# Loading of tile 0's transposed activations in column-block pieces, with the landing counts of the activation-tile semaphores

A Trainium2 kernel in raw Bass, reviewed for correctness before it was run.

## The reference

~~~python
import numpy as np
import jax
import jax.numpy as jnp
def _softmax(x, axis=-1):
    return jax.nn.softmax(x, axis=axis)
def _gelu(x):
    return jax.nn.gelu(x, approximate=True)
def _silu(x):
    return jax.nn.silu(x)
def _sigmoid(x):
    return jax.nn.sigmoid(x)
def _layernorm(x, axis=-1, eps=1e-05):
    m = jnp.mean(x, axis=axis, keepdims=True)
    v = jnp.var(x, axis=axis, keepdims=True)
    return (x - m) / jnp.sqrt(v + eps)
def _scatter_add(tgt, idx, src, axis=0):
    return tgt.at[idx].add(src)
def _segment_sum(src, seg, n):
    return jax.ops.segment_sum(src, seg, n)
kernel_name = 'mk_cond_resid_d4_seqx_r8_13f0e5'
def setup_inputs(seed: int=0):
    np.random.seed(seed)
    _w = jnp.asarray
    def _rec_inputs():
        import jax
        import jax.numpy as jnp
        _rk = jax.random.key(seed)
        x = 7.22e-05 + 1 * jax.random.normal(jax.random.fold_in(_rk, 1), (64, 32, 512), jnp.float32)
        _lenS = 32 - jax.random.randint(jax.random.fold_in(_rk, 7), (64,), 0, max(1, 32 // 4) + 1, jnp.int32)
        _lenS2 = 32 - jax.random.randint(jax.random.fold_in(_rk, 8), (64,), 0, max(1, 32 // 4) + 1, jnp.int32)
        itok_B_2_6 = jax.random.randint(jax.random.fold_in(_rk, 11), (64,), 2, 7, jnp.int32)
        itok_B_0_15 = jax.random.randint(jax.random.fold_in(_rk, 12), (64,), 0, 16, jnp.int32)
        itok_B_0_7 = jax.random.randint(jax.random.fold_in(_rk, 13), (64,), 0, 8, jnp.int32)
        return (x, itok_B_2_6, itok_B_0_15, itok_B_0_7)
    x, itok_B_2_6, itok_B_0_15, itok_B_0_7 = _rec_inputs()
    def _L0_cond_setup():
        import jax, jax.numpy as jnp
        import numpy as np
        B, N, H, F = (4, 64, 512, 1376)
        L, R, RANK = (1, 16, 16)
        SCALE = 0.5
        key = jax.random.key(seed)
        ks = jax.random.split(key, 12)
        nrm = lambda k, shape, fan: jax.random.normal(k, shape, jnp.float32) * fan ** (-0.5)
        inp = {'x': jax.random.normal(ks[0], (B, N, H), jnp.float32), 'W_gate': nrm(ks[1], (F, H), H), 'W_up': nrm(ks[2], (F, H), H), 'W_down': nrm(ks[3], (H, F), F), 'A_gate': nrm(ks[4], (L, R, RANK, H), H), 'B_gate': nrm(ks[5], (L, R, F, RANK), RANK), 'A_up': nrm(ks[6], (L, R, RANK, H), H), 'B_up': nrm(ks[7], (L, R, F, RANK), RANK), 'A_down': nrm(ks[8], (L, R, RANK, F), F), 'B_down': nrm(ks[9], (L, R, H, RANK), RANK), 'lora_indices': jax.random.randint(ks[10], (B,), 0, R), 'layer_idx': 0}
        return inp
    _L0_cond_all = _L0_cond_setup()
    _L0_cond_in = {k: v for k, v in _L0_cond_all.items() if k in ('W_gate', 'W_up', 'W_down', 'A_gate', 'B_gate', 'A_up', 'B_up', 'A_down', 'B_down')}
    del _L0_cond_all
    def _L1_cond_setup():
        import jax, jax.numpy as jnp
        import numpy as np
        B, C, T = (64, 32, 512)
        S, D = (16, 32)
        key = jax.random.key(seed)
        k1, k2, k3 = jax.random.split(key, 3)
        x = jax.random.normal(k1, (B, C, T), dtype=jnp.float32)
        condition = jax.random.randint(k2, (B,), 0, S, dtype=jnp.int64)
        bound = float(np.sqrt(6.0 / C))
        weights = jax.random.uniform(k3, (S, C, D), dtype=jnp.float32, minval=-bound, maxval=bound)
        return {'x': x, 'condition': condition, 'weights': weights}
    _L1_cond_all = _L1_cond_setup()
    _L1_cond_in = {k: v for k, v in _L1_cond_all.items() if k in ('weights',)}
    del _L1_cond_all
    def _L2_cond_setup():
        import jax, jax.numpy as jnp
        import numpy as np
        TOP_K = 2
        LANG_BIAS = 5.0
        SCALING = 32.0 / 16.0
        LANGUAGE_PAD_ID = -1
        key = jax.random.key(seed)
        ks = jax.random.split(key, 6)
        B, T, D, O, E, R = (4, 256, 512, 512, 8, 16)
        x = jax.random.normal(ks[0], (B, T, D), dtype=jnp.float32)
        language_ids = jax.random.randint(ks[1], (B,), 0, E).astype(jnp.int64)
        W = jax.random.normal(ks[2], (O, D), dtype=jnp.float32) * (1.0 / np.sqrt(D))
        Wr = jax.random.normal(ks[3], (E, D), dtype=jnp.float32) * (1.0 / np.sqrt(D))
        A = jax.random.normal(ks[4], (E, R, D), dtype=jnp.float32) * (1.0 / np.sqrt(D))
        Bm = jax.random.normal(ks[5], (O, R), dtype=jnp.float32) * 0.0
        Bm = jnp.broadcast_to(Bm, (E, O, R)) + jax.random.normal(ks[5], (E, O, R), dtype=jnp.float32) * 0.02
        return {'x': x, 'language_ids': language_ids, 'W': W, 'Wr': Wr, 'A': A, 'B': Bm}
    _L2_cond_all = _L2_cond_setup()
    _L2_cond_in = {k: v for k, v in _L2_cond_all.items() if k in ('W', 'Wr', 'A', 'B')}
    del _L2_cond_all
    def _L3_cond_setup():
        import jax, jax.numpy as jnp
        import numpy as np
        NUM_CONDITIONS = 16
        IN_CH = 32
        OUT_CH = 32
        B = 64
        T = 512
        key = jax.random.key(seed)
        k_x, k_w, k_c = jax.random.split(key, 3)
        x = jax.random.normal(k_x, (B, IN_CH, T), dtype=jnp.float32)
        bound = float(np.sqrt(6.0 / IN_CH))
        weights = jax.random.uniform(k_w, (NUM_CONDITIONS, IN_CH, OUT_CH), dtype=jnp.float32, minval=-bound, maxval=bound)
        condition = jax.random.randint(k_c, (B,), 0, NUM_CONDITIONS, dtype=jnp.int64)
        return {'x': x, 'weights': weights, 'condition': condition}
    _L3_cond_all = _L3_cond_setup()
    _L3_cond_in = {k: v for k, v in _L3_cond_all.items() if k in ('weights',)}
    del _L3_cond_all
    return {'x': x, 'itok_B_2_6': itok_B_2_6, 'itok_B_0_15': itok_B_0_15, 'itok_B_0_7': itok_B_0_7, 'L0_cond_W_gate': _L0_cond_in['W_gate'], 'L0_cond_W_up': _L0_cond_in['W_up'], 'L0_cond_W_down': _L0_cond_in['W_down'], 'L0_cond_A_gate': _L0_cond_in['A_gate'], 'L0_cond_B_gate': _L0_cond_in['B_gate'], 'L0_cond_A_up': _L0_cond_in['A_up'], 'L0_cond_B_up': _L0_cond_in['B_up'], 'L0_cond_A_down': _L0_cond_in['A_down'], 'L0_cond_B_down': _L0_cond_in['B_down'], 'L1_cond_weights': _L1_cond_in['weights'], 'L2_cond_W': _L2_cond_in['W'], 'L2_cond_Wr': _L2_cond_in['Wr'], 'L2_cond_A': _L2_cond_in['A'], 'L2_cond_B': _L2_cond_in['B'], 'L3_cond_weights': _L3_cond_in['weights']}
def reference(x, itok_B_2_6, itok_B_0_15, itok_B_0_7, L0_cond_W_gate, L0_cond_W_up, L0_cond_W_down, L0_cond_A_gate, L0_cond_B_gate, L0_cond_A_up, L0_cond_B_up, L0_cond_A_down, L0_cond_B_down, L1_cond_weights, L2_cond_W, L2_cond_Wr, L2_cond_A, L2_cond_B, L3_cond_weights):
    import jax
    import jax.numpy as jnp
    def _L0_cond_ref(x, W_gate, W_up, W_down, A_gate, B_gate, A_up, B_up, A_down, B_down, lora_indices, layer_idx):
        import jax, jax.numpy as jnp
        import numpy as np
        B, N, H, F = (4, 64, 512, 1376)
        L, R, RANK = (1, 16, 16)
        SCALE = 0.5
        def lora_add(base, inp, A, B):
            Ab = A[layer_idx][lora_indices]
            Bb = B[layer_idx][lora_indices]
            t = jnp.einsum('bri,bni->bnr', Ab, inp)
            return base + jnp.einsum('bor,bnr->bno', Bb, t) * SCALE
        gate = lora_add(jnp.einsum('bnh,fh->bnf', x, W_gate), x, A_gate, B_gate)
        up = lora_add(jnp.einsum('bnh,fh->bnf', x, W_up), x, A_up, B_up)
        act = jax.nn.silu(gate) * up
        down = lora_add(jnp.einsum('bnf,hf->bnh', act, W_down), act, A_down, B_down)
        return down
    def _L1_cond_ref(x, condition, weights):
        import jax, jax.numpy as jnp
        import numpy as np
        B, C, T = (64, 32, 512)
        S, D = (16, 32)
        W = weights[condition]
        return jnp.einsum('bct,bcd->bdt', x, W)
    def _L2_cond_ref(x, language_ids, W, Wr, A, B):
        import jax, jax.numpy as jnp
        import numpy as np
        TOP_K = 2
        LANG_BIAS = 5.0
        SCALING = 32.0 / 16.0
        LANGUAGE_PAD_ID = -1
        base = jnp.einsum('btd,od->bto', x, W)
        E = Wr.shape[0]
        logits = jnp.einsum('btd,ed->bte', x.astype(jnp.float32), Wr.astype(jnp.float32))
        expert_targets = language_ids
        valid = expert_targets >= 0
        tgt = jnp.where(valid, expert_targets, 0)
        bias = jax.nn.one_hot(tgt, E, dtype=logits.dtype) * LANG_BIAS
        bias = jnp.where(valid[:, None], bias, 0.0)
        logits = logits + bias[:, None, :]
        topw, topi = jax.lax.top_k(logits, TOP_K)
        weights = jax.nn.softmax(topw, axis=-1)
        gates = jnp.sum(jax.nn.one_hot(topi, E, dtype=weights.dtype) * weights[..., None], axis=-2)
        gates = gates.astype(x.dtype)
        h = jnp.einsum('btd,erd->bter', x, A)
        lora_out = jnp.einsum('bter,bte,eor->bto', h, gates, B)
        return base + SCALING * lora_out
    def _L3_cond_ref(x, weights, condition):
        import jax, jax.numpy as jnp
        import numpy as np
        NUM_CONDITIONS = 16
        IN_CH = 32
        OUT_CH = 32
        B = 64
        T = 512
        W = weights[condition]
        return jnp.einsum('bct,bcd->bdt', x, W)
    x = x + _L0_cond_ref(x, L0_cond_W_gate, L0_cond_W_up, L0_cond_W_down, L0_cond_A_gate, L0_cond_B_gate, L0_cond_A_up, L0_cond_B_up, L0_cond_A_down, L0_cond_B_down, itok_B_2_6, 0)
    x = x + _L1_cond_ref(x, itok_B_0_15, L1_cond_weights)
    x = x + _L2_cond_ref(x, itok_B_0_7, L2_cond_W, L2_cond_Wr, L2_cond_A, L2_cond_B)
    x = x + _L3_cond_ref(x, L3_cond_weights, itok_B_0_15)
    return x
_drawn_inputs = setup_inputs
def setup_inputs(seed=0):
    import zlib
    import numpy as np
    out = dict(_drawn_inputs(seed))
    spreads = {}
    factors = {}
    for name, (base, spread) in spreads.items():
        noise = np.random.default_rng([zlib.crc32(name.encode()), seed]).standard_normal(out[name].shape)
        drawn = base * np.exp(spread * noise) if base else spread * noise
        out[name] = jnp.asarray(drawn.astype(out[name].dtype))
    for name, factor in factors.items():
        out[name] = (out[name] * factor).astype(out[name].dtype)
    return out
~~~

## The kernel before

This version passed the check below.

Parts that the change does not touch are left out, as marked.

~~~python
from contextlib import ExitStack
import numpy as np
import concourse.bass as bass
from concourse import mybir
F32 = mybir.dt.float32
F32R = mybir.dt.float32r
I32 = mybir.dt.int32
U32 = mybir.dt.uint32
ALU = mybir.AluOpType
ACT = mybir.ActivationFunctionType
AX_X = mybir.AxisListType.X
P = 128
BATCHES, CH, H = 64, 32, 512
F = 1376
RANK = 16
ADAPTERS = 16
CONDS = 16
EXPERTS = 8
LORA_SCALE = 0.5
LANG_BIAS = 5.0
SCALING = 2.0
ROWS = BATCHES * CH
HC = H // P
NT = ROWS // P
TB = P // CH
TR = TB * RANK
FC = -(-F // P)
CHUNKS = [(1024, F), (0, 512), (512, 1024)]
NC = len(CHUNKS)
STEPS = NT * NC
AW = 2 * TR
GATE0 = CHUNKS[0][1] - CHUNKS[0][0]
GATE0_PITCH = AW + GATE0 + AW
HALF = H // 2
AD_HALF = TR // 2
D_COLS = HALF + AD_HALF
A_GU = HC * 2 * RANK
A_WORDS = A_GU + FC * RANK
W13_FIRST = 8
BD = 8
H_HALF = EXPERTS * RANK // 2
# ... lines 42 to 49 left out
CONST_COLS = {}
# ... lines 51 to 66 left out
CONSTS = const_array()
ORDER = [(0, 0), (0, 1), (1, 0), (0, 2), (1, 1), (1, 2)] + [(i, n) for i in range(2, NT) for n in range(NC)]
FREE = 6
MOVED = range(4, STEPS - 3)
MOVED_X2 = 3
PLAIN = NT - 3
# ... lines 73 to 83 left out
def gu_done(i):
    return step_of(i, NC - 1) + 1
def x_pieces(i):
    return [(0, HC // 2), (HC // 2, HC)] if i == 0 else [(0, HC)]
def wgu_items(n, m):
# ... lines 89 to 94 left out
def plain_loads(s):
# ... lines 96 to 100 left out
    i, n = ORDER[s]
    return [("x", i + 1, 0)] if n == 0 and 2 <= i < NT - 1 else []
def a_items(i, part=None):
    return [("a", i, b, part) for b in range(TB)]
def gathers(s):
# ... lines 106 to 115 left out
    if s + 1 < STEPS:
        out.append(("b", s + 1))
    if n < 2 and i + 1 < NT:
        out += a_items(i + 1)[n * TB // 2:(n + 1) * TB // 2]
    if n == 0 and i >= 3:
        out.append(("bd", i - 1))
    if 0 <= s - W13_FIRST < NT:
# ... lines 123 to 150 left out
NO_SPLIT = ("gate", "tm", "tc", "tdm", "x1")
EARLY_T = 2
def bass_conditioned_residual_chain(nc, x_t, x_rows, it_cond, it_lang, wgu, wd, a_all, a_gu, a_d, b_d,
# ... lines 154 to 157 left out
    with ExitStack() as ctx:
        def sb(name, shape, dt=F32, stack=ctx):
            return stack.enter_context(nc.sbuf_tensor(name, [P, *shape], dt))
        def ps(name, shape, stack=ctx):
            return stack.enter_context(nc.psum_tensor(name, [P, *shape], F32))
        def sb_raw(name, shape, stack=ctx):
            with nc.sbuf_tensor(name + "_raw", [P, *shape], F32) as raw:
                pass
            return sb(name, shape, F32R, stack), raw
        def sem(name):
            return ctx.enter_context(nc.semaphore(name))
# ... lines 169 to 176 left out
        x_scratch = nc.dram_tensor("x_after_l0", [ROWS, H], F32, kind="Internal").ap()
        x2_scratch = nc.dram_tensor("x2_blocks", [2, P, H], F32, kind="Internal").ap()
        act_scratch = nc.dram_tensor("act_blocks", [2, P, H], F32, kind="Internal").ap()
        bd_scratch = nc.dram_tensor("bd13", [NT, P, 4 * P], F32, kind="Internal").ap()
# ... lines 181 to 193 left out
        xt1, xt1_raw = sb_raw("xt1", [2, HC, P], mem_a)
        xt, xt_raw = (xt0, xt1), (xt0_raw, xt1_raw)
        wd_sb, wd_raw = sb_raw("wd_sb", [FC, 2, 2, AD_HALF + HALF + AD_HALF], mem_a)
        act = sb("act", [2, H], F32, mem_a)
        with nc.sbuf_tensor("a_raw1", [P, TB, A_WORDS], F32) as a_raw1:
# ... lines 199 to 212 left out
        mem_a.close()
        banks_a = ExitStack()
        gu_ps = {i: [ps(f"gu_ps{i}_{m}", [H], banks_a) for m in range(2)] for i in (1, 0)}
        down_ps = ps("down_ps", [2, H], banks_a)
        act_t = ps("act_t", [HC, P], banks_a)
        t_ps = ps("t_ps", [EARLY_T, 2, P], banks_a)
        banks_a.close()
        x1 = sb("x1", [2, H])
        route = sb("route", [2, 64])
        w2ra_hl, w2ra_raw = sb_raw("w2ra_hl", [2, HC, L2_COLS])
        x2 = sb("x2", [3, H])
        lang5 = sb("lang5", [NT, EXPERTS])
        order = sb("order", [2, EXPERTS], U32)
        bd13_hl = sb("bd13_hl", [BD, 2, 2, P], F32R)
        x1_hl = sb("x1_hl", [2, 2, H], F32R)
        b2_hl, b2_raw = sb_raw("b2_hl", [2, H])
        hg = sb("hg", [2, P])
        hgt_hl = sb("hgt_hl", [2, 2, P], F32R)
        x2t_hl = sb("x2t_hl", [2, 2, HC, P], F32R)
        x3 = sb("x3", [3, H])
        x3_hl = sb("x3_hl", [2, 2, H], F32R)
        y = sb("y", [2, H])
        x2_blk = sb("x2_blk", [2, H])
        x2_landed = sb("x2_landed", [2, H])
        l1_ps = ps("l1_ps", [H])
        x2t_ps = ps("x2t_ps", [HC, P])
        l2_ps = [ps(f"l2_ps{i}", [2, H]) for i in range(2)]
        hgt_ps = ps("hgt_ps", [H])
        l3_ps = ps("l3_ps", [H])
        def pieces(t):
            return [(0, H)] if t < NT - 1 else [(0, HALF), (HALF, H)]
        def l3_of(t, n):
            a, b = pieces(t)[n]
            return (l3_ps if t < NT - 1 else (l1_ps, hgt_ps)[n])[:, a:b]
        def y_of(t):
            return y[:, t % 2, :] if t < NT - 1 else x1[:, t % 2, :]
        def halves(v, a, b):
            return v[:, a:b].rearrange("p (j n) -> p j n", n=HALF)
        def moved_x2(t):
            return sum(k % 2 == t % 2 for k in range(MOVED_X2, t + 1))
        def by_piece(v):
            return v.rearrange("p (b j r) -> p j b r", b=TB, j=HC)
        def x3_count(t, n=0):
            return (s_x3, 1) if t == PLAIN else (s_x3b, t - PLAIN + n)
        def base_of(t, a, b):
            return l2_ps[t % 2][:, a // HALF:b // HALF, 0:HALF]
        def logits_of(t):
            at = L2_WIDTH[0]
            return l2_ps[t % 2][:, 1, at:at + EXPERTS]
        def h_of(t):
            return l2_ps[t % 2][:, :, HALF:HALF + H_HALF].rearrange("p j (e r) -> p j e r", r=RANK)
        s_const = sem("s_const")
        s_ident = sem("s_ident")
        s_const2 = sem("s_const2")
        s_warm = sem("s_warm")
        s_idx = sem("s_idx")
        s_wgu_in = [[[sem(f"s_wgu_in{n}_{m}_{c}") for c in range(HC)] for m in range(2)] for n in range(NC)]
        s_wd_in = [sem(f"s_wd_in{f}") for f in range(FC)]
        s_xt_in = [sem(f"s_xt_in{i}") for i in range(2)]
        s_a_in = sem("s_a_in")
        s_a0_in = [sem(f"s_a0_in{part}") for part in range(2)]
        s_a1_in = sem("s_a1_in")
        s_b_in = [sem(f"s_b_in{i}") for i in range(2)]
        s_bd_in = sem("s_bd_in")
        s_xin = [sem(f"s_xin{i}") for i in range(2)]
        s_xout = [sem(f"s_xout{i}") for i in range(2)]
        s_tx = sem("s_tx")
        s_tm = sem("s_tm")
        s_turn = sem("s_turn")
        s_tt = sem("s_tt")
        s_tc = sem("s_tc")
        s_gu = sem("s_gu")
        s_silu = sem("s_silu")
        s_mul = sem("s_mul")
        s_actt = sem("s_actt")
        s_blocks = sem("s_blocks")
        s_aout = sem("s_aout")
        s_ain = sem("s_ain")
        s_hi = sem("s_hi")
        s_lo = sem("s_lo")
        s_d = sem("s_d")
        s_tdm = sem("s_tdm")
        s_dl = sem("s_dl")
        s_x1 = sem("s_x1")
        s_w = [sem(f"s_w{c}") for c in range(HC + 1)]
        s_w13 = [sem(f"s_w13_{i}") for i in range(2)]
        s_bdout = sem("s_bdout")
        s_bdin = [sem(f"s_bdin{i}") for i in range(BD)]
        s_x1in = [sem(f"s_x1in{i}") for i in range(2)]
        s_unit = sem("s_unit")
        s_wunit = sem("s_wunit")
        s_whi = sem("s_whi")
        s_wlo = sem("s_wlo")
        s_lang = sem("s_lang")
        s_bd = sem("s_bd")
        s_bdhi = sem("s_bdhi")
        s_bdlo = sem("s_bdlo")
        s_x1hi = sem("s_x1hi")
        s_x1lo = sem("s_x1lo")
        s_l1 = sem("s_l1")
        s_x2 = sem("s_x2")
        s_x2out = [sem(f"s_x2out{i}") for i in range(2)]
        s_x2in = [sem(f"s_x2in{i}") for i in range(2)]
        s_x2t = sem("s_x2t")
        s_x2thi = sem("s_x2thi")
        s_x2tlo = sem("s_x2tlo")
        s_logits = sem("s_logits")
        s_base = sem("s_base")
        s_dve = sem("s_dve")
        s_gap = sem("s_gap")
        s_exp = sem("s_exp")
        s_hg = sem("s_hg")
        s_hgt = sem("s_hgt")
        s_hgthi = sem("s_hgthi")
        s_hgtlo = sem("s_hgtlo")
        s_l2 = sem("s_l2")
        s_x3 = sem("s_x3")
        s_x3b = sem("s_x3b")
        s_x3hi = sem("s_x3hi")
        s_x3lo = sem("s_x3lo")
        s_l3 = sem("s_l3")
        s_y = sem("s_y")
        s_y2 = sem("s_y2")
        s_out = [sem(f"s_out{i}") for i in range(2)]
        def wgu_parts(n, m, c):
            if n == 0 and m == 0:
                own = slice(AW, AW + GATE0)
                return wg0_raw[:, 1, c, own], wg0_sb[:, 0, c, own], wg0_sb[:, 1, c, own]
            if n == 0:
                return wu0_raw[:, 1, c, :], wu0_sb[:, 0, c, :], wu0_sb[:, 1, c, :]
            w, raw = ((w1_sb, w1_raw), (w2_sb, w2_raw))[n - 1]
            return raw[:, m, 1, c, :], w[:, m, 0, c, :], w[:, m, 1, c, :]
        def gate_moving(i, n, c):
            if n or i < 2:
                return wgu_parts(n, 0, c)[1:]
            at = i % 2 * AW
            return [wg0_sb[:, part, c, at:at + AW + GATE0] for part in range(2)]
        def a_slot(i):
            return slice(0, AW) if i % 2 == 0 else slice(AW + GATE0, GATE0_PITCH)
        def bank(s, m):
            return gu_ps[slot(s)][m][:] if slot(s) < 2 else down_ps[:, m, :]
        def gate_of(s):
            i, n = ORDER[s]
            at = AW if n == 0 and i % 2 == 0 else 0
            return bank(s, 0)[:, at:at + width(n)]
        def up_of(s):
            return bank(s, 1)[:, 0:width(ORDER[s][1])]
        def t_of(i):
            at = 0 if i % 2 == 0 else GATE0
            return bank(step_of(i, 0), 0)[:, at:at + AW]
        def act_of(s):
            w = width(ORDER[s][1])
            if s in MOVED:
                return act[:, 1, 0:w]
            return act[:, slot(s), 0:w] if slot(s) < 2 else x_res[:, 1, 0:w]
        act_blk = act[:, 0, :]
        def landed_act(n):
            return by_piece(x_res[:, 1, :])[:, 0:n, :, :]
        def moved(d):
            return d - MOVED[0] + 1
        def act_in(d):
            return s_ain, 16 * HC * moved(d)
        def act_part(d, part):
            return act_hl[:, d % 2, part, 0:len(pieces_of(d % NC)), :].rearrange("p j (b r) -> p j b r", b=TB)
        def base_cols(i):
            at = (1 - i % 2) * AD_HALF
            return down_ps[:, :, at:at + HALF]
        def masked_t():
            return t_m[:].rearrange("p (m b r) -> p m b r", m=2, r=RANK)
        def masked_td():
            return t_m[:, 0:TR].rearrange("p (b r) -> p b r", r=RANK)
        def td_of(i):
            at = i % 2 * HALF
            return down_ps[:, :, at:at + AD_HALF]
        def parts(job):
            kind = job[0]
            if kind == "wgu":
                return wgu_parts(*job[1:])
            if kind == "wd":
                f = job[1]
                k, w = cw(f), slice(AD_HALF, AD_HALF + HALF)
                return wd_raw[0:k, f, 1, :, w], wd_sb[0:k, f, 0, :, w], wd_sb[0:k, f, 1, :, w]
            if kind == "x":
                _, i, h = job
                hc = slice(*x_pieces(i)[h])
                return xt_raw[i % 2][:, 1, hc, :], xt[i % 2][:, 0, hc, :], xt[i % 2][:, 1, hc, :]
            if kind == "b":
                k, w = job[1] % 2, 2 * width(ORDER[job[1]][1])
                return b_raw[:, k, 1, 0:w], b_sel[:, k, 0, 0:w], b_sel[:, k, 1, 0:w]
            if kind == "bd":
                return bd_hl_raw[:, 1, :], bd_hl[:, 0, :], bd_hl[:, 1, :]
            raise ValueError(kind)
        def landing(it):
            kind = it[0]
            if kind == "wgu":
                c = it[3] - it[3] % 2 if it[1:3] == (0, 1) else it[3]
                return s_wgu_in[it[1]][it[2]][c], 16
            if kind == "wd":
                return s_wd_in[it[1]], 16
            if kind == "x":
                return s_xt_in[it[1] % 2], 16 * (it[1] // 2 + 1)
            if kind == "b":
                return s_b_in[it[1] % 2], 16 * (it[1] // 2 + 1)
            if kind == "bd":
                return s_bd_in, 16 * (it[1] + 1)
            raise ValueError(kind)
        def a_of(job):
            kind, i = job
            raw = a_raw1 if i == 1 else a_raw
            if kind == "at":
                return [(raw[:, :, 0:A_GU].rearrange("p b (c w) -> p c b w", c=HC),
                         *[wg0_sb[:, part, :, a_slot(i)].rearrange("p c (b w) -> p c b w", b=TB)
                           for part in range(2)])]
            out = []
            for half in range(2):
                first = half * TB // 2
                cols = slice(0, AD_HALF) if i % 2 == 0 else slice(AD_HALF + HALF, 2 * AD_HALF + HALF)
                out.append((raw[:, first:first + TB // 2, A_GU:].rearrange("p b (c r) -> p c b r", r=RANK),
                            *[wd_sb[:, :, part, half, cols].rearrange("p c (b r) -> p c b r", r=RANK)
                              for part in range(2)]))
            return out
        def w2_parts(n):
            if n < HC:
                return w2ra_raw[:, 1, n, :], w2ra_hl[:, 0, n, :], w2ra_hl[:, 1, n, :]
            return b2_raw[:, 1, :], b2_hl[:, 0, :], b2_hl[:, 1, :]
        def s_lo_of(job):
            return split_no[job]
        def chunk_done(n):
            return STEPS - NC + n + 1
        block = ctx.enter_context(nc.Block())
        @block.sync
        def _(sp):
            def store_tile(i):
                sp.wait_ge(s_x1, i + 1)
                sp.dma_start(x_scratch[i * P:(i + 1) * P, :], x_res[:, 0, :]).then_inc(s_xout[i % 2], 16)
            def load(it):
                kind = it[0]
                dst = parts(it)[0]
                if kind == "wgu":
                    _, n, m, c = it
                    at = 2 * HC * CHUNKS_AT[n] + (m * HC + c) * width(n)
                    src = wgu[:, at:at + width(n)]
                    if (n, m) == (0, 1):
                        if c % 2:
                            return
                        dst = wu0_raw[:, 1, c:c + 2, :]
                        src = wgu[:, at:at + 2 * width(n)].rearrange("p (c n) -> p c n", n=width(n))
                elif kind == "wd":
                    src = wd[it[1] * P:it[1] * P + cw(it[1]), :].rearrange("p (j n) -> p j n", n=HALF)
                else:
                    _, i, h = it
                    if i >= 2:
                        sp.wait_ge(s_gu, gu_done(i - 2))
                    if h:
                        return
                    dst = xt_raw[i % 2][:, 1, :, :]
                    src = x_t[:, i, :].rearrange("p (c n) -> p c n", n=P)
                sp.dma_start(dst, src).then_inc(landing(it)[0], 16)
            def load_tile(t):
                sp.wait_ge(s_xout[t % 2], 16 * (t // 2 + 1))
                if t >= 2:
                    sp.wait_ge(s_x1lo, t - 1)
                sp.dma_start(x1[:, t % 2, :], x_scratch[t * P:(t + 1) * P, :]).then_inc(s_x1in[t % 2], 16)
            def store_bd(t):
                sp.wait_ge(s_bdlo, t + 1)
                sp.dma_start(bd_scratch[t, :, :], bd_hl13[:].bitcast(F32).rearrange("p a m n -> p (a m n)")).then_inc(s_bdout, 16)
            def load_bd(t):
                sp.wait_ge(s_bdout, 16 * (t + 1))
                if t >= BD:
                    sp.wait_ge(s_l3, t - BD + 1)
                sp.dma_start(bd13_hl[:, t % BD, :, :, :].bitcast(F32).rearrange("p a m n -> p (a m n)"),
                             bd_scratch[t, :, :]).then_inc(s_bdin[t % BD], 16)
            def move_act(d):
                sp.wait_ge(s_blocks, moved(d))
                sp.dma_start(act_scratch[d % 2, :, :], act_blk).then_inc(s_aout, 16)
                if d - 1 in MOVED:
                    sp.wait_ge(s_lo, s_lo_of(("act", d - 1)))
                else:
                    sp.wait_ge(s_actt, pe_transposed(down_no(2)))
                sp.wait_ge(s_aout, 16 * moved(d))
                for j in range(HC):
                    sp.dma_start(x_res[j * CH:(j + 1) * CH, 1, :].rearrange("f (b n) -> f b n", b=TB),
                                 act_scratch[d % 2, :, j * P:(j + 1) * P].rearrange("(b f) n -> f b n", b=TB)
                                 ).then_inc(s_ain, 16)
            for s in range(-1, STEPS):
                for it in plain_loads(s):
                    if it == ("wgu", 1, 1, 0):
                        sp.dma_start(ident_sb[:], unit).then_inc(s_ident, 16)
                    if it == wd_items(1)[0]:
                        sp.wait_ge(*landing(("b", 3)))
                    load(it)
                if s == 0:
                    sp.dma_start(itok[:, 0, :], it_cond.partition_broadcast(P)).then_inc(s_const2, 16)
                    sp.dma_start(itok[:, 1, :], it_lang.partition_broadcast(P)).then_inc(s_const2, 16)
                if s == STEPS - 3:
                    sp.wait_ge(s_lo, s_lo_of(("adt", NT - 1)))
                    load_tile(0)
                    load_tile(1)
                if s == STEPS - 2:
                    sp.wait_ge(s_gu, chunk_done(0))
                    for c in range(HC):
                        sp.dma_start(w2_parts(c)[0], w2ra_t[c * P:(c + 1) * P, :]).then_inc(s_w[c], 16)
                    for t in range(3):
                        load_bd(t)
                if s == STEPS - 1:
                    sp.wait_ge(s_gu, chunk_done(1))
                    sp.dma_start(w2_parts(HC)[0], b2).then_inc(s_w[HC], 16)
                    for t in range(3, BD):
                        load_bd(t)
                if s == 4:
                    sp.dma_start(x_res[:, 0, :], x_rows[0:P, :]).then_inc(s_xin[0], 16)
                if s - 1 in MOVED:
                    move_act(s - 1)
                if s == 5:
                    store_tile(0)
                    sp.wait_ge(s_xout[0], 16)
                    sp.dma_start(x_res[:, 0, :], x_rows[P:2 * P, :]).then_inc(s_xin[1], 16)
                if 0 <= s - W13_FIRST - 2 < NT:
                    store_bd(s - W13_FIRST - 2)
                if s >= FREE:
                    i, n = ORDER[s]
                    if n == 2:
                        store_tile(i - 1)
                        sp.wait_ge(s_xout[(i - 1) % 2], 16 * ((i - 1) // 2 + 1))
                        sp.dma_start(x_res[:, 0, :], x_rows[i * P:(i + 1) * P, :]).then_inc(s_xin[i % 2], 16)
            def store_x2(t):
                sp.wait_ge(s_x2, t + 1)
                if t - 2 >= MOVED_X2:
                    sp.wait_ge(s_x2in[t % 2], 16 * HC * moved_x2(t - 2))
                sp.dma_start(x2_scratch[t % 2, :, :], x2_blk[:, t % 2, :]).then_inc(s_x2out[t % 2], 16)
            def load_x2(t):
                if t - 2 >= MOVED_X2:
                    sp.wait_ge(s_x2tlo, t - 1)
                sp.wait_ge(s_x2out[t % 2], 16 * moved_x2(t))
                for j in range(HC):
                    sp.dma_start(x2_landed[j * CH:(j + 1) * CH, t % 2, :].rearrange("f (b n) -> f b n", b=TB),
                                 x2_scratch[t % 2, :, j * P:(j + 1) * P].rearrange("(b f) n -> f b n", b=TB)
                                 ).then_inc(s_x2in[t % 2], 16)
            load_tile(2)
            load_tile(3)
            load_tile(4)
            store_tile(NT - 1)
            for k in range(1, NT + 3):
                if MOVED_X2 <= k + 2 < NT:
                    store_x2(k + 2)
                if k + 4 < NT:
                    load_tile(k + 4)
                if BD <= k + 5 < NT:
                    load_bd(k + 5)
                if k >= 3:
                    u = k - 3
                    for n, (a, b) in enumerate(pieces(u)):
                        sp.wait_ge(*((s_y, u + 1) if n == 0 else (s_y2, 1)))
                        sp.dma_start(out[u * P:(u + 1) * P, a:b], y_of(u)[:, a:b]).then_inc(s_out[u % 2], 16)
                if MOVED_X2 <= k + 2 < NT:
                    load_x2(k + 2)
            for i in range(2):
                sp.wait_ge(s_out[i], 16 * sum(len(pieces(t)) for t in range(i, NT, 2)))
        @block.gpsimd
        def _(pool):
            def gather(dst, table, idx, s):
                nc.gpsimd.indirect_dma_start(
                    out=dst, out_offset=None, in_=table,
                    in_offset=bass.IndirectOffsetOnAxis(ap=idx, axis=0)).then_inc(s, 16)
            def gather_item(it):
                kind = it[0]
                if kind == "a":
                    _, i, b, part = it
                    if b == 0 and part == 0:
                        pool.wait_ge(s_idx, IDX_BATCH)
                    elif b == 0 and i >= 2:
                        pool.wait_ge(s_lo, s_lo_of(("adt", 0 if i == 2 else i - 1)))
                    at = i * TB + b
                    dst, landed = (a_raw1, s_a1_in) if i == 1 else (a_raw, s_a_in)
                    if part is None:
                        gather(dst[:, b, :], a_all, idx_batch[:, at:at + 1], landed)
                    elif part == 0:
                        gather(dst[:, b, 0:A_GU], a_gu, idx_batch[:, at:at + 1], s_a0_in[0])
                    else:
                        gather(dst[:, b, A_GU:], a_d, idx_batch[:, at:at + 1], s_a0_in[1])
                elif kind == "b":
                    s = it[1]
                    if s == 0:
                        pool.wait_ge(s_idx, IDX_RANK)
                    if s >= 2:
                        pool.wait_ge(s_gu, s - 1)
                    i, n = ORDER[s]
                    gather(parts(it)[0], b_gu[n], idx_rank[:, i:i + 1], landing(it)[0])
                elif kind == "bd":
                    i = it[1]
                    if i >= 1:
                        pool.wait_ge(s_dl, i)
                    gather(parts(it)[0], b_d, idx_rank[:, i:i + 1], landing(it)[0])
                else:
                    t = it[1]
                    if t == 0:
                        pool.wait_ge(s_idx, N_IDX)
                    if t >= 2:
                        pool.wait_ge(s_bd, t - 1)
                    gather(w13_raw[:, t % 2, :], w13, idx_ch[:, t:t + 1], s_w13[t % 2])
            def block_diagonals(t):
                pool.wait_ge(s_w13[t % 2], 16 * (t // 2 + 1))
                unit = w13_raw[:, t % 2, :].rearrange("p (m d) -> p m d", d=CH)
                pool.tensor_tensor(unit, unit, const("unit_ch").unsqueeze(1).to_broadcast([P, 2, CH]),
                                   ALU.add).then_inc(s_unit, 1)
                pool.wait_ge(s_unit, t + 1)
                if t >= 1:
                    pool.wait_ge(s_bdlo, t)
                for m in range(2):
                    ins = pool.tensor_tensor(
                        bd_raw[:, m, :].rearrange("p (b d) -> p b d", b=TB),
                        w13_raw[:, t % 2, m * CH:(m + 1) * CH].unsqueeze(1).to_broadcast([P, TB, CH]),
                        const("is_ch").unsqueeze(2).to_broadcast([P, TB, CH]), ALU.mult)
                ins.then_inc(s_bd, 1)
            def low_bd(t):
                pool.wait_ge(s_bdhi, t + 1)
                split = slice(0, 2 if t < PLAIN else 1)
                pool.tensor_tensor(bd_hl13[:, 1, split, :], bd_raw[:, split, :],
                                   bd_hl13[:, 0, split, :].bitcast(F32), ALU.subtract).then_inc(s_bdlo, 1)
            def low_x1(t):
                pool.wait_ge(s_x1hi, t + 1)
                pool.tensor_tensor(x1_hl[:, t % 2, 1, :], x1[:, t % 2, :],
                                   x1_hl[:, t % 2, 0, :].bitcast(F32), ALU.subtract).then_inc(s_x1lo, 1)
            def unit_w2(c):
                pool.wait_ge(s_w[c], 16)
                at = c * P // HALF * L2_WIDTH[0] + c * P % HALF
                w = w2ra_raw[:, 1, c, at:at + P]
                pool.tensor_tensor(w, w, ident, ALU.add).then_inc(s_wunit, 1)
            for s in range(-1, STEPS):
                for job in gathers(s):
                    gather_item(job)
                t = s - W13_FIRST - 2
                if 0 <= t < NT:
                    low_bd(t)
                if 0 <= t + 1 < NT:
                    block_diagonals(t + 1)
                if s == STEPS - 2:
                    for c in range(HC):
                        unit_w2(c)
                if s == STEPS - 1:
                    low_x1(0)
                    low_x1(1)
                    gather_item(("bd", NT - 1))
            for t in range(2, NT):
                low_x1(t)
        @block.scalar
        def _(sc):
            sc.dma_start(head_sb[:], head).then_inc(s_const, 16)
            sc.wait_ge(s_warm, 1)
            sc.activation(warm[:], warm[:], ACT.Silu)
            def hi(out_, in_):
                sc.copy(out_, in_).then_inc(s_hi, 1)
            def hi_all(operands):
                for raw, h, _ in operands:
                    ins = sc.copy(h, raw)
                ins.then_inc(s_hi, 1)
            def job_hi(job):
# ... lines 670 to 1096 left out
        def _(pe):
# ... lines 1098 to 1111 left out
            def gate(s, c0, c1):
                i, n = ORDER[s]
                out_ = gate_of(s) if n or i < 2 else bank(s, 0)[:, 0:AW + GATE0]
                if c0 == 0 and slot_before(s) is not None:
                    pe.wait_ge(s_mul, slot_before(s) + 1)
                if c0 == 0 and n == 0 and i >= 1:
                    pe.wait_ge(s_lo, s_lo_of(("x", i, 0)))
                if c0 == 0 and n == 0 and i >= 2:
                    pe.wait_ge(s_lo, s_lo_of(("at", i)))
                for c in range(c0, c1):
                    if i == 0:
                        pe.wait_ge(s_lo, s_lo_of(("wgu", n, 0, c)))
                        if n == 0 and c % 2 == 0:
                            pe.wait_ge(s_lo, s_lo_of(("x", 0, c // 2)))
                    mm = product(out_, x_of(i, c), gate_moving(i, n, c), c == 0, False)
                if n == 0 and i >= 2 and c1 == HC:
                    mm.then_inc(s_tx, 1)
            def up(s, c0, c1):
# ... lines 1130 to 1165 left out
            def down(d):
# ... lines 1167 to 1175 left out
                for j, f in enumerate(pieces_of(n)):
# ... lines 1177 to 1180 left out
                    for half in range(2):
                        mm = product(down_ps[:, half, 0:D_COLS], a_hl,
                                     [wd_sb[0:w, f, part, half, at:at + D_COLS] for part in range(2)],
                                     n == 0 and j == 0, False)
                mm.then_inc(s_d, 1)
            def down_adapters(i):
                pe.wait_ge(s_lo, max(s_lo_of(("td", i)), s_lo_of(("bd", i))))
                for half in range(2):
                    cols = slice(half * HALF, (half + 1) * HALF)
                    mm = stacked(base_cols(i)[:, half, :], td_hl[:], [bd_hl[:, part, cols] for part in range(2)])
                mm.then_inc(s_dl, 1)
# ... lines 1192 to 1209 left out
            def l2_base(t, half, c0=0, c1=HC):
# ... lines 1211 to 1219 left out
                for c in range(c0, c1):
                    if t == 0 and half == 1:
                        pe.wait_ge(s_wlo, c + 1)
                    x_hl = x2t_hl[:, t % 2, 0, c, :], x2t_hl[:, t % 2, 1, c, :]
# ... lines 1224 to 1233 left out
            def experts(t):
# ... lines 1235 to 1237 left out
                for half in range(2):
                    cols = slice(half * HALF, (half + 1) * HALF)
                    mm = product(l2_ps[t % 2][:, half, 0:HALF], (hgt_hl[:, t % 2, 0, :], hgt_hl[:, t % 2, 1, :]),
                                 (b2_hl[:, 0, cols], b2_hl[:, 1, cols]), False, True)
# ... lines 1242 to 1361 left out
IDX_BATCH = 1
IDX_RANK = IDX_BATCH + 3
N_IDX = IDX_RANK + 3 + 2
CHUNKS_AT = [sum(width(k) for k in range(n)) for n in range(NC)]
# ... lines 1366 to 1369 left out
def kernel(**inputs):
# ... lines 1371 to 1385 left out
    arrays = {
        "x_t": rows.T.reshape(HC, P, NT, P).transpose(1, 2, 0, 3).reshape(P, NT, HC * P),
        "x_rows": rows,
        "it_cond": a["itok_B_0_15"], "it_lang": a["itok_B_0_7"],
# ... lines 1390 to 1405 left out
    args = [nc.dram_tensor(k, v.shape, mybir.dt.from_np(v.dtype), kind="ExternalInput").ap()
            for k, v in arrays.items()]
    args.append(nc.dram_tensor("out", (ROWS, H), F32, kind="ExternalOutput").ap())
# ... lines 1409 to 1412 left out
~~~

## The change

Tile 0's transposed activations are split into high and low parts in two pieces, but one DMA used to bring in the whole tile. The change issues one DMA per piece, using the same `x_pieces` bounds as the split jobs, so work on the first two contraction blocks can start after half the bytes. `landing` is recounted so that the second piece waits for one more completion and later even tiles account for the extra increment.

~~~diff
--- before.py
+++ after.py
@@ -409,9 +409,10 @@
                 return s_wgu_in[it[1]][it[2]][c], 16
             if kind == "wd":
                 return s_wd_in[it[1]], 16
             if kind == "x":
-                return s_xt_in[it[1] % 2], 16 * (it[1] // 2 + 1)
+                _, i, h = it
+                return s_xt_in[i % 2], 16 * (i // 2 + 1 + (i % 2 == 0 and i > 0) + h)
             if kind == "b":
                 return s_b_in[it[1] % 2], 16 * (it[1] // 2 + 1)
             if kind == "bd":
                 return s_bd_in, 16 * (it[1] + 1)
@@ -462,12 +463,11 @@
                 else:
                     _, i, h = it
                     if i >= 2:
                         sp.wait_ge(s_gu, gu_done(i - 2))
-                    if h:
-                        return
-                    dst = xt_raw[i % 2][:, 1, :, :]
-                    src = x_t[:, i, :].rearrange("p (c n) -> p c n", n=P)
+                    hc = slice(*x_pieces(i)[h])
+                    dst = xt_raw[i % 2][:, 1, hc, :]
+                    src = x_t[:, i, :].rearrange("p (c n) -> p c n", n=P)[:, hc, :]
                 sp.dma_start(dst, src).then_inc(landing(it)[0], 16)
             def load_tile(t):
                 sp.wait_ge(s_xout[t % 2], 16 * (t // 2 + 1))
                 if t >= 2:
~~~

## The check

The check is the build for the chip, then a run in the instruction-level simulator with its race detector on. The run must end, and the outputs must be finite and agree with the reference within bounds. The ways it can end:

A. it passes
B. a data race: two accesses to the same memory (SBUF, PSUM or DRAM) that nothing orders, a PSUM bank conflict among them
C. a semaphore race: a wait that different increments can meet, or an increment or clear that is not ordered with a wait and can change what the wait sees
D. deadlock or hang: instructions wait on each other for ever, whether the build finds the cycle, the simulator stops, or the run times out
E. NaN or inf turns up in an output or on the way
F. wrong values: finite, but they differ from the reference by more than the check allows
G. a read of memory that was never written or still holds another tile's data, or an access out of bounds
H. the build refuses the kernel: no space, an operand or instruction that the hardware rules do not allow, or a check of the builder such as low-precision accumulation
I. the chip stops the program with an error

## The review, before the run

The change touches the `"x"` branch of `load`, its target in `landing`, and through them `s_xt_in` and `xt_raw`.

**Totals on `s_xt_in`.**
- On `s_xt_in[0]`, tile 0 now adds 16 twice and each later even tile adds 16.
- `16 * (i // 2 + 1 + (i % 2 == 0 and i > 0) + h)` gives 16 and 32 for the two pieces of tile 0, 48 for tile 2 and 144 for tile 14. Nine DMAs add 144, so the last target is reachable.
- On `s_xt_in[1]`, tile 1 gives 16, tile 3 gives 32 and tile 15 gives 128, from eight DMAs. No wait overshoots, so there is no hang.

**Shapes and coverage.**
- `x_pieces(0)` is `[(0, 2), (2, 4)]`. Destination `xt_raw[0][:, 1, hc, :]` and source `[:, hc, :]` are both `[128, 2, 128]`.
- The two pieces are disjoint and cover the tile. For `i > 0` the slice is `(0, 4)`, the old transfer.
- `parts` uses the same `hc`, so each split job reads exactly one DMA's bytes. No out-of-bounds access or missing block arises.

**Reuse of the slot.**
- Tile 2's load waits on `sp.wait_ge(s_gu, gu_done(0))`. That follows the PE's use of tile 0, which waits on the low parts of both pieces.
- Tile 2's increment therefore cannot mix with tile 0's. The same chain holds for every later tile, since only one DMA per tile remains.

**Two tile-0 DMAs on one semaphore.** This is the place that deserves the least trust.
- The pieces are issued from the SP queue during the opening loads, and both increment `s_xt_in[0]`.
- The SP code shown has no wait between them. The first SP waits come later: `landing(("b", 3))` before the second group of down weights, and `s_gu` for tile 2.
- Both transfers can therefore be in flight together.
- The consumer of piece 0 is told to wait for `s_xt_in[0] >= 16`; piece 1 waits for 32. The split jobs' code is elided, but `landing` is the only source of their targets.
- Only the 32 target names a definite state. The 16 target can be met by piece 0 alone, by piece 1 alone, or by a mixture.
- The Trainium skill's page "DMA: Bandwidth & Descriptors" says a DMA's 16 is made of separate completions from up to 16 engines. It also says two DMAs in flight on one semaphore can fill an earlier count before the earlier data has landed.
- Each piece spans 128 partitions, so it uses 16 engines. Nine completions of piece 0 plus seven of piece 1 make 16, with seven engines' share of piece 0 missing.
- The same page states that sharing a queue does not order completion, so issue order from SP does not rescue the wait.
- The ScalarE copy for `("x", 0, 0)` could then read bytes of `xt_raw[0][:, 1, 0:2, :]` still being written.

**Contrast with the rest of the kernel.**
- Split loads elsewhere have a semaphore per piece: `s_wgu_in` per block, `s_wd_in` per block, `s_w` per block, and `s_a0_in` per part of tile 0's gather.
- Where DMAs share one, as in `s_ain`, the target is the full batch `16 * HC * moved(d)`, or a consumer wait separates them.
- The old code had one DMA and a target of 16 for both jobs, which was unambiguous.

**Other suspicions.**
- Numerics are unchanged, and no PSUM bank or allocation moves.
- The build sees ordinary strided DMAs with a contiguous last dimension.
- If the detector did not object, atomic in-order increments in the simulator could give correct values. A detector that judges possible increments will refuse the first wait.

Chances: A 11%, B 8%, C 76%, D 1%, E 1%, F 1%, G 1%, H 1%, I 0%.

Forecast: C

## The result

The version failed with a semaphore race.

~~~text
SemaphoreRace: Activation (I-1497) waits for semaphore $140 s_xt_in0 >= 16, which can be met by SP (I-52) (incremented it to 16) and also by SP (I-55) (incremented it to 32): on hardware the wait may pass after either.
~~~

## The repair

A later version passed the same check. Against the failing version:

~~~diff
--- before.py
+++ after.py
@@ -262,18 +262,19 @@
         def h_of(t):
             return l2_ps[t % 2][:, :, HALF:HALF + H_HALF].rearrange("p j (e r) -> p j e r", r=RANK)
         s_const = sem("s_const")
         s_ident = sem("s_ident")
         s_const2 = sem("s_const2")
         s_warm = sem("s_warm")
         s_idx = sem("s_idx")
         s_wgu_in = [[[sem(f"s_wgu_in{n}_{m}_{c}") for c in range(HC)] for m in range(2)] for n in range(NC)]
         s_wd_in = [sem(f"s_wd_in{f}") for f in range(FC)]
+        s_x0_in = sem("s_x0_in")
         s_xt_in = [sem(f"s_xt_in{i}") for i in range(2)]
         s_a_in = sem("s_a_in")
         s_a0_in = [sem(f"s_a0_in{part}") for part in range(2)]
         s_a1_in = sem("s_a1_in")
         s_b_in = [sem(f"s_b_in{i}") for i in range(2)]
         s_bd_in = sem("s_bd_in")
         s_xin = [sem(f"s_xin{i}") for i in range(2)]
         s_xout = [sem(f"s_xout{i}") for i in range(2)]
         s_tx = sem("s_tx")
@@ -405,19 +406,19 @@
         def landing(it):
             kind = it[0]
             if kind == "wgu":
                 c = it[3] - it[3] % 2 if it[1:3] == (0, 1) else it[3]
                 return s_wgu_in[it[1]][it[2]][c], 16
             if kind == "wd":
                 return s_wd_in[it[1]], 16
             if kind == "x":
                 _, i, h = it
-                return s_xt_in[i % 2], 16 * (i // 2 + 1 + (i % 2 == 0 and i > 0) + h)
+                return (s_x0_in, 16) if h else (s_xt_in[i % 2], 16 * (i // 2 + 1))
             if kind == "b":
                 return s_b_in[it[1] % 2], 16 * (it[1] // 2 + 1)
             if kind == "bd":
                 return s_bd_in, 16 * (it[1] + 1)
             raise ValueError(kind)
         def a_of(job):
             kind, i = job
             raw = a_raw1 if i == 1 else a_raw
             if kind == "at":
~~~

## Which parts matter

Each of these was run through the same check:

- only the part of the repair at lines 271 to 271 (from `s_xt_in = [sem(f"s_xt_in{i}") for i in range(2)]`) of the failing version: failed with a semaphore race, as before

## Why

The fault is that two increments which nothing orders share one semaphore, while one consumer waits for only the first.

After the change, `load` issues one DMA per piece. For tile 0, `x_pieces(0)` gives two pieces. `landing` returns `s_xt_in[i % 2], 16 * (i // 2 + 1 + (i % 2 == 0 and i > 0) + h)`. So `("x", 0, 0)` lands on `s_xt_in[0]` with target 16, and `("x", 0, 1)` lands on the same semaphore with target 32.

In the `"x"` branch SP waits only under `if i >= 2:`. Tile 0's two DMAs therefore have no wait between them there, and both can be in flight together.

The formula gives 16 on `s_xt_in[0]` for no other job. Tile 2 gives 48 and later even tiles give more. The Activation wait in the message is thus the wait for piece 0.

In the simulator SP I-52 raised the count to 16 and SP I-55 raised it to 32. These are the semaphore's first two increments. Tile 2's load, the next on it, waits on `sp.wait_ge(s_gu, gu_done(0))`, so both belong to tile 0's pieces. Either DMA alone supplies 16. The wait for piece 0 can then pass on piece 1's bytes, which is what the tool says.

The wait for 32 needs both DMAs and was not named. The totals were right, so no target was out of reach. The old code had one DMA for the whole tile, and 16 could only mean that DMA.

The repair's effective line is the new return: `return (s_x0_in, 16) if h else (s_xt_in[i % 2], 16 * (i // 2 + 1))`. Since `h` is nonzero only for tile 0's second piece, that piece gets its own semaphore. The target 16 on `s_xt_in[0]` is then piece 0 alone, and 16 on `s_x0_in` is piece 1 alone.

Tile 2 goes back to target 32. Its DMA is still held by the `s_gu` wait until tile 0's products are done, and those products follow the low parts made from both pieces. This cures the fault and does not merely quiet the check: each of tile 0's two waits can now be met only by the DMA whose bytes it guards.

The declaration `s_x0_in = sem("s_x0_in")` does nothing alone. That part was run and failed as before, because no line used the new semaphore. The return line needs the declaration for its name to exist. The return line without the declaration was not run.

The split itself is not at fault. The repair leaves the piecewise `dst` and `src` in `load`, and the repaired version passes. Making both jobs wait for 32 on the shared semaphore would also remove the ambiguity, but would give up the earlier start (not run).

The evidence does not settle which of I-52 and I-55 carries which piece, because the opening part of `plain_loads` is left out. It also does not show whether the values in the simulator would have been right, since the detector's finding came first.

## On a chip

By the Trainium skill's page "DMA: Bandwidth & Descriptors" it would be a real hazard on the chip: a DMA's 16 is the sum of separate engine completions, so nine from piece 0 and seven from piece 1 could meet the wait while part of piece 0 has not landed. ScalarE could then copy stale bytes into the high part. No run on a chip is shown, nor how often it would happen or how far the output would move.

## The review in hindsight

The review was right in both cause and letter. The deciding step was to ask which DMAs can bring `s_xt_in[0]` to 16, not whether the targets add up: "The 16 target can be met by piece 0 alone, by piece 1 alone, or by a mixture." It had already shown that the totals fit, and did not take that as proof of safety. It also kept tile 2 apart by quoting the `s_gu` wait, which narrowed the fault to tile 0's two pieces.

One supporting line is loose. It says split loads elsewhere have a semaphore per piece, with "`s_wgu_in` per block". For `it[1:3] == (0, 1)`, `landing` rounds `c` down to an even number, because one DMA brings two blocks. For `s_wgu_in` the pattern is one semaphore per DMA, which still supports the conclusion.

## What to carry to other kernels

When one DMA is split into several so that a consumer can start after the first, give each piece its own semaphore, or order the later DMA's issue behind the earlier wait. A running count of 16, 32 and so on is not enough for DMAs in flight together, even from one queue and even when every total is reachable. For each wait, list every increment that could have happened by then and ask whether a different set could reach the target.
